# A change to a kernel

A Trainium2 kernel in raw Bass. Each change is traced through the code before it is run; then its result is given, and at the end why.

## The inputs

The reference program's inputs, by name, type and shape:

~~~text
L0_attn_x: float32 [2, 2048, 256]
L0_attn_W_q: float32 [256, 256]
L0_attn_W_k: float32 [256, 256]
L0_attn_W_v: float32 [256, 256]
L0_attn_W_o: float32 [256, 256]
L0_ffn_w_router: float32 [256, 16]
L0_ffn_w_fc: float32 [16, 256, 128]
L0_ffn_w_gate: float32 [16, 256, 128]
L0_ffn_w_proj: float32 [16, 128, 256]
L0_c: float32 [2, 256]
L0_wmod: float32 [256, 1536]
L1_attn_Wq: float32 [256, 256]
L1_attn_Wk: float32 [256, 256]
L1_attn_Wv: float32 [256, 256]
L1_attn_Wo: float32 [256, 256]
L1_ffn_W_qkv: float32 [256, 768]
L1_ffn_b_qkv: float32 [768]
L1_ffn_W_gate: float32 [256, 8]
L1_ffn_b_gate: float32 [8]
L1_ffn_W_experts: float32 [8, 256, 256]
L1_ffn_b_experts: float32 [8, 256]
L1_c: float32 [2, 256]
L1_wmod: float32 [256, 1536]
~~~

## The kernel

This version passes the check below. Parts that the changes do not touch are left out, as marked.

~~~python
from collections import namedtuple
from contextlib import ExitStack
import numpy as np
import concourse.bass as bass
from concourse import mybir
ALU = mybir.AluOpType
ACT = mybir.ActivationFunctionType
AX = mybir.AxisListType
F32 = mybir.dt.float32
BF16 = mybir.dt.bfloat16
F32R = mybir.dt.float32r
I32 = mybir.dt.int32
U32 = mybir.dt.uint32
ds = bass.ds
P = 128
B, T, D = 2, 2048, 256
NH, HD = 16, 16
NT = B * T // P
TPB = T // P
G = 512
TPG = G // P
GPB = T // G
KH = D // P
HG = 4
# ... lines 25 to 27 left out
NPART = 2
NSHIFT = 2
SHIFT0 = 2 * HD
LOROWS = NSHIFT + HD
XROWS = SHIFT0 + LOROWS
HROWS = 64
# ... lines 34 to 38 left out
EPS_LN, EPS_LIN = 1e-5, 1e-6
# ... lines 40 to 43 left out
def allocators(ctx, nc, tag):
    sems = []
    def semaphore(name):
        sems.append(nc.alloc_semaphore(f"{tag}_{name}"))
        return sems[-1]
    def clear():
        if sems:
            nc.clear_and_free_semaphores(sems)
            nc.all_engine_barrier()
    ctx.callback(clear)
    return (lambda name, shape, dt=F32: ctx.enter_context(nc.sbuf_tensor(f"{tag}_{name}", shape, dt)),
            lambda name, shape, dt=F32: ctx.enter_context(nc.psum_tensor(f"{tag}_{name}", shape, dt)),
            semaphore)
def settle(eng, m):
    eng.sem_inc(m.settled, 1)
def group_of(b, q):
    return b * GPB + q
# ... lines 61 to 162 stand in the diff
        stats=sb("ln_stats", [P, TPG, 6]), mv=sb("ln_mv", [P, TPG, 2]), std=sb("ln_std", [P, TPG]),
        rstd=sb("ln_rstd", [P, TPG]), z=sb("ln_z", [P, TPG, D]), hT=sb("ln_hT", [P, ring * KH, G]),
        zT=pb("ln_zT", [P, KH, G]),
        stats_done=sem("ln_stats_done"), var_ready=sem("ln_var_ready"), std_ready=sem("ln_std_ready"),
        rstd_ready=sem("ln_rstd_ready"), z_ready=sem("ln_z_ready"), zT_ready=sem("ln_zT_ready"),
        h_ready=sem("ln_h_ready"))
def ln_stats(nc, dve, m, ln, n, tile):
# ... lines 170 to 174 left out
    for t in range(TPG):
        nc.vector.bn_aggr(ln.mv[:, t], ln.stats[:, t]).then_inc(ln.var_ready, 1)
def ln_normalize(nc, dve, m, ln, n, tile, z_free):
    dve.wait_ge(ln.std_ready, n + 1)
    nc.vector.reciprocal(ln.rstd[:], ln.std[:]).then_inc(ln.rstd_ready, 1)
# ... lines 180 to 182 left out
    for t in range(TPG):
        nc.vector.tensor_scalar(ln.z[:, t], m.x[:, ds(tile + t, 1)].rearrange("p a d -> p (a d)"),
                                ln.mv[:, t, 0:1], ln.rstd[:, t:t + 1], ALU.subtract, ALU.mult).then_inc(ln.z_ready, 1)
def ln_tensor(nc, pe, m, ln, n):
    pe.wait_ge(ln.h_ready, n * KH)
    for t in range(TPG):
        pe.wait_ge(ln.z_ready, n * TPG + t + 1)
        for half in range(KH):
            last = nc.tensor.transpose(ln.zT[:, half, t * P:(t + 1) * P], ln.z[:, t, half * P:(half + 1) * P], m.ident[:])
    last.then_inc(ln.zT_ready, 1)
def ln_root(nc, act, m, ln, n):
    act.wait_ge(ln.var_ready, n * TPG + TPG)
    nc.scalar.activation(ln.std[:], ln.mv[:, :, 1], ACT.Sqrt, bias=m.eps[:, 0:1]).then_inc(ln.std_ready, 1)
def ln_shift(nc, act, m, ln, n, b, layer, which, h_free=lambda: None, slot=0):
    act.wait_ge(ln.zT_ready, n + 1)
    h_free()
    for half in range(KH):
        shift = m.modv[:, layer, 2 * which, half, ds(b, 1)]
        scale = m.modv[:, layer, 2 * which + 1, half, ds(b, 1)]
        dst = ln.hT[:, ds(slot * KH + half, 1)].rearrange("p a n -> p (a n)")
        nc.scalar.activation(dst, ln.zT[:, half], ACT.Identity, bias=shift, scale=scale).then_inc(ln.h_ready, 1)
def split_buffers(ctx, nc, tag):
    sb, pb, sem = allocators(ctx, nc, tag)
    return named(
        whole=sb("sp_whole", [P, 4, G]), parts=sb("sp_parts", [P, 4, NPART, G], F32R),
        whole_ready=sem("sp_whole_ready"), hi_ready=sem("sp_hi_ready"),
        lo_ready=sem("sp_lo_ready"), stored=sem("sp_stored"))
def split_scalar_hi(nc, act, sp, n, a):
    act.wait_ge(sp.whole_ready, n * 4 + a + 1)
    act.wait_ge(sp.stored, n * (16 * 4 * NPART))
    nc.scalar.activation(sp.parts[:, a, 0], sp.whole[:, a], ACT.Copy).then_inc(sp.hi_ready, 1)
def split_vector_lo(nc, dve, sp, n, a):
    dve.wait_ge(sp.hi_ready, n * 4 + a + 1)
    nc.vector.tensor_tensor(sp.parts[:, a, 1], sp.whole[:, a], sp.parts[:, a, 0].bitcast(F32), ALU.subtract).then_inc(sp.lo_ready, 1)
def split_store(sync, io, sp, n, b, q, paired):
    for a in range(4):
        sync.wait_ge(sp.lo_ready, n * 4 + a + 1)
        r = a % 2
        for part, (dram, row0) in enumerate((((io.q_hi, 0), (io.q_lo, NSHIFT)), ((io.k_hi, 0), (io.k_lo, 0)))[a // 2]):
            rows = dram[ds(b, 1)].rearrange("a h c t -> (a h) c t")[:, row0:row0 + HD, ds(q * G, G)]
# ... lines 223 to 226 left out
            sync.dma_start(dst, sp.parts[:, a, part].bitcast(F32)).then_inc(sp.stored, 16)
def store_values(sync, io, va, v_copied, v_stored, n, b, q):
    sync.wait_ge(v_copied, n * 2 + 2)
# ... lines 230 to 235 left out
MAXI = HG * TPG * 2
FIRST = MAXI + 2 * LEAD
CUTS = 32
NQ, NK, NSH = 16 * 6, 16 * 6, 16 * 2 * NSHIFT
def attention_inputs(ctx, nc, tag):
    sb, _, sem = allocators(ctx, nc, tag)
    return named(q=sb("q_sb", [P, QR, PAIRS, G], F32R), k=[sb("k_sb0", [P, PAIRS, T], F32R)],
# ... lines 243 to 247 left out
                 shift_stored=sem("shift_stored"))
def set_shift_rows(nc, k, ai):
    for half in range(2):
        row = half * HROWS + SHIFT0
# ... lines 252 to 258 stand in the diff
        j = k // MAXI
        if k % MAXI == 0:
            pe.wait_ge(ai.q_loaded[j], NQ)
        if k >= 2:
            pe.wait_ge(ai.slot_taken, k - 1)
        pair, tile, part = maximum_parts(k % MAXI)
        for half in range(2):
            rows = slice(half * HROWS, half * HROWS + XROWS)
# ... lines 267 to 278 stand in the diff
        for half in range(2):
            parts = ai.part_max[:, j % 2, :, half].rearrange("p (a c) -> p a c", c=GPB)
            ins = nc.vector.reduce_max(ai.row_max[:, half * PAIRS * TPG:(half + 1) * PAIRS * TPG], parts, AX.X)
        ins.then_inc(ai.rowmax_step, 1)
    elif s == 1:
        dve.wait_ge(ai.rowmax_step, n * 3 + 1)
        nc.vector.tensor_copy(ai.max_parts[:, 0:CUTS // 2], ai.row_max[:]).then_inc(ai.rowmax_step, 1)
    elif s == 2:
# ... lines 287 to 289 left out
    elif s == 3:
# ... lines 291 to 294 left out
def store_shift(eng, io, ai, n, j):
# ... lines 296 to 298 left out
    for part in range(NSHIFT):
        for half in range(2):
# ... lines 301 to 303 left out
            eng.dma_start(dst, src[part:part + 1, half]).then_inc(ai.shift_stored, 16)
def heads_of(dram):
    return dram.rearrange("b (i g p s) c t -> (b i) g s c p t", g=NHG, p=PAIRS, s=2)
def load_queries(eng, io, ai, it, j):
    q_raw, q_hi, q_lo = ai.q[:].bitcast(F32), heads_of(io.q_hi), heads_of(io.q_lo)
    for half in range(2):
        row = half * HROWS
        for row0, rows, dram in ((0, HD, q_hi), (HD, HD, q_hi), (SHIFT0, LOROWS, q_lo)):
            src = dram[ds(it, 1), j // GPB, half].rearrange("a c p t -> (a c) p t")
            eng.dma_start(q_raw[row + row0:row + row0 + rows, j % QR],
                          src[:, :, (j % GPB) * G:(j % GPB + 1) * G]).then_inc(ai.q_loaded[j % QR], 16)
def load_keys(eng, io, ai, k, it, g):
    k_hi, k_lo = heads_of(io.k_hi), heads_of(io.k_lo)
    for half in range(2):
        row = half * HROWS
        for row0, dram in ((0, k_hi), (HD, k_lo), (SHIFT0 + NSHIFT, k_hi)):
            src = dram[ds(it, 1), g, half].rearrange("a c p t -> (a c) p t")
            eng.dma_start(k[:].bitcast(F32)[row + row0:row + row0 + HD], src).then_inc(ai.k_loaded[g % 2], 16)
def store_and_load_ahead(sync, io, ai, va, v_copied, v_stored, sp, paired):
    for q in range(GPB):
        n = GPB + q
        store_values(sync, io, va, v_copied, v_stored, n, 1, q)
        split_store(sync, io, sp, n, 1, q, paired=paired)
        if q == 0:
            sync.wait_ge(sp.stored, GPB * 16 * 4 * NPART)
            load_keys(sync, io, ai, ai.k[0], 0, 0)
# ... lines 330 to 338 stand in the diff
        stored = [sem(f"stored{r}") for r in range(2)]
        PAIRS_OF = B * GPB // 2
        place = lambda i, slot: (2 * i + slot, i // (GPB // 2), i % (GPB // 2) * 2 + slot)
        w_qk = sb("w_qk", [P, KH, 4 * P])
        w_v = sb("w_v", [P, KH, D])
        cos, sin = sb("cos", [P, T]), sb("sin", [P, T])
        prod = sb("prod", [P, 4, G])
# ... lines 346 to 361 stand in the diff
                for a in range(4):
                    sync.wait_ge(lo_ready[slot], i * 4 + a + 1)
                    for part, (dram, row0) in enumerate((((io.q_hi, 0), (io.q_lo, NSHIFT)), ((io.k_hi, 0), (io.k_lo, 0)))[a // 2]):
                        rows = dram[ds(b, 1)].rearrange("a h c t -> (a h) c t")[:, row0:row0 + HD, ds(q * G, G)]
                        dst = rows[:, a % 2 * (HD // 2):(a % 2 + 1) * (HD // 2)]
                        sync.dma_start(dst, parts[:, slot, a, part].bitcast(F32)).then_inc(stored[slot], 16)
            with sync.Fori(0, GPB // 2) as i:
                for slot in range(2):
                    store_group(i, slot)
            for q in range(GPB):
                store_group(GPB // 2 + q // 2, q % 2)
                if q == 0:
                    for slot in range(2):
                        sync.wait_ge(stored[slot], GPB // 2 * 16 * 4 * NPART)
# ... lines 376 to 387 stand in the diff
            pool.wait_ge(ai.rows_set, 2)
            with pool.Fori(0, PAIRS_OF) as i:
                for slot in range(2):
                    n = 2 * i + slot
                    for a in range(4):
# ... lines 393 to 411 stand in the diff
                        dve.wait_ge(whole_ready, n * 4 + 2 * a)
                        for r, (src, by) in enumerate(((0, c), (1, s), (0, s), (1, c))):
                            nc.vector.tensor_tensor(prod[:, r], qk_ps[:, 2 * a + src], by, ALU.mult).then_inc(prod_ready, 1)
                        dve.wait_ge(prod_ready, n * 8 + 4 * a + 4)
# ... lines 416 to 426 stand in the diff
                act.wait_ge(stored[slot], i * (16 * 4 * NPART))
                nc.scalar.activation(parts[:, slot, a, 0], whole[:, slot, a], ACT.Copy).then_inc(hi_ready, 1)
            with act.Fori(0, PAIRS_OF) as i:
                for slot in range(2):
                    n, b, q = place(i, slot)
                    b_next, _ = next_group(b, q)
                    ln_root(nc, act, m, ln, n + 1)
                    for a in range(2):
                        split_hi(i, slot, a)
                    ln_shift(nc, act, m, ln, n + 1, b_next, 0, 0, lambda: act.wait_ge(v_ready, n * 2), 1 - slot)
                    act.wait_ge(v_stored, n * (16 * NHG))
                    for pair in range(2):
                        act.wait_ge(v_ready, n * 2 + pair + 1)
                        dst = va[:, 2 * pair:2 * pair + 2].rearrange("p t (h c) -> p t h c", c=AUG)[:, :, :, 0:HD]
                        src = v_ps[:, 2 * pair:2 * pair + 2].rearrange("p t (h c) -> p t h c", c=HD)
# ... lines 442 to 451 stand in the diff
                    h = ln.hT[:, slot * KH:(slot + 1) * KH]
                    pe.wait_ge(ln.h_ready, n * KH + KH)
                    pe.wait_ge(prod_ready, n * 8)
                    for a in range(4):
                        for kh in range(KH):
                            last = nc.tensor.matmul(qk_ps[:, a], w_qk[:, kh, a * P:(a + 1) * P], h[:, kh],
                                                    start=(kh == 0), stop=(kh == KH - 1))
                        last.then_inc(qk_ready, 1)
                    ln_tensor(nc, pe, m, ln, n + 1)
                    pe.wait_ge(v_copied, n * 2)
                    for t in range(TPG):
                        for kh in range(KH):
                            last = nc.tensor.matmul(v_ps[:, t], h[:, kh, t * P:(t + 1) * P], w_v[:, kh],
                                                    start=(kh == 0), stop=(kh == KH - 1))
# ... lines 466 to 472 stand in the diff
RESULT_AT = 2
ZEROS = 2048
def softmax_attention(nc, m, io, ai, tag, zero_slots=False, last=False):
    with ExitStack() as ctx:
        sb, pb, sem = allocators(ctx, nc, tag)
        q_sb, k_sb = ai.q, [ai.k[0], sb("k_sb1", [P, PAIRS, T], F32R)]
        v_sb = sb("v_sb", [P, 2, TPB, VROW])
        probs = sb("probs", [P, 2, HG, G])
        part_max = ai.part_max
        o_sb = sb("o_sb", [P, G // 32, 32])
        inv = sb("inv", [P, G // 32])
        o_div = sb("o_div", [P, 2, G // 32, HD])
        s_ps = pb("s_ps", [P, SB, G])
        max_ps = pb("max_ps", [P, 2, 2, G])
        o_ps = pb("o_ps", [P, G])
# ... lines 488 to 495 left out
        zeros = sb("zeros", [P, ZEROS])
# ... lines 497 to 502 left out
        block = ctx.enter_context(nc.Block())
# ... lines 504 to 510 left out
        def store_result(eng, n, it, j):
            rows = [att_rows[ds(it, 1), j // GPB, h, j % GPB].rearrange("a i k c -> (a i) k c") for h in range(HG)]
            eng.wait_ge(o_ready, n + 1)
            for h in reversed(range(HG)):
                eng.dma_start(rows[h], o_div[32 * h:32 * h + 32, j % 2]).then_inc(o_stored, 16)
        def load_result(eng, n, it, q):
            rows = io.att_rows[ds(it, 1), q * G:(q + 1) * G].rearrange("a (t p) d -> p (a t) d", p=P)
            dst = m.att[:, ds(it, 1), q * TPG:(q + 1) * TPG].rearrange("p a t d -> p (a t) d")
            eng.wait_ge(o_stored, (n + 1) * 16 * HG)
            eng.dma_start(dst, rows).then_inc(att_loaded, 16)
        @block.sync
        def _(sync):
# ... lines 523 to 552 left out
        def _(pool):
            set_shift_rows(nc, k_sb[1], ai)
            if zero_slots:
                pool.wait_ge(rows_set, 4)
                nc.gpsimd.memset(zeros[:], 0.0).then_inc(zero_ready, 1)
                pool.wait_ge(zero_ready, 1)
                pool.wait_ge(exp_done, KT * HG)
                flat = io.slot_rows.rearrange("(p n) d -> p (n d)", p=P)
                for k in range(SLOTS * D // P // ZEROS):
                    pool.dma_start(flat[:, k * ZEROS:(k + 1) * ZEROS], zeros[:]).then_inc(slots_zeroed, 16)
                pool.wait_ge(slots_zeroed, 16 * (SLOTS * D // P // ZEROS))
            if last:
                out = io.out.rearrange("(t p) d -> p t d", p=P)
                for i in range(B * GPB):
                    att, xs = m.att[:, i // GPB, i % GPB * TPG:(i % GPB + 1) * TPG], m.x[:, i * TPG:(i + 1) * TPG]
                    gate = m.gates[:, 1, 1, i // GPB].unsqueeze(1).broadcast_to([P, TPG, D])
                    pool.wait_ge(att_loaded, (i + 1) * 16)
                    nc.gpsimd.tensor_tensor(att, att, gate, ALU.mult).then_inc(att_scaled, 1)
                    pool.wait_ge(att_scaled, i + 1)
                    nc.gpsimd.tensor_tensor(xs, xs, att, ALU.add).then_inc(x_added, 1)
                    pool.wait_ge(x_added, i + 1)
                    pool.dma_start(out[:, i * TPG:(i + 1) * TPG], xs).then_inc(out_stored, 16)
                pool.wait_ge(out_stored, 16 * B * GPB)
        @block.tensor
        def _(pe):
            def maxima(used, r, j, k, it2):
# ... lines 579 to 586 left out
                pair, tile, part = maximum_parts(k)
                for half in range(2):
                    rows = slice(half * HROWS, half * HROWS + XROWS)
# ... lines 590 to 595 left out
            def scores(n, j, u, h, first=False):
# ... lines 597 to 604 left out
                pair, rows = h // 2, slice(h % 2 * HROWS, h % 2 * HROWS + XROWS)
                nc.tensor.matmul(s_ps[:, (j * EXPS + u * HG + h) % SB], k_sb[j // GPB % 2][rows, pair, u * P:(u + 1) * P],
                                 q_sb[rows, j % QR, pair], start=True, stop=True).then_inc(s_ready, 1)
            def values(n, j, u, it, part):
# ... lines 609 to 615 left out
                cols = slice(part * (G // 2), (part + 1) * (G // 2))
# ... lines 617 to 664 left out
        def _(act):
            def exps(n, j, u, h):
                c = n * EXPS + u * HG + h
                act.wait_ge(s_ready, c + 1)
                nc.scalar.activation(probs[:, u % 2, h], s_ps[:, (j * EXPS + u * HG + h) % SB], ACT.Exp,
                                     scale=float(HD) ** -0.5).then_inc(exp_done, 1)
            with act.Fori(0, NIT) as it:
                for j in range(NB):
                    n = it * NB + j
                    for u in range(KT):
                        for h in range(HG):
                            if h == 0:
                                if j > 0 or u > 1:
                                    act.wait_ge(pv_done, n * KT + u - 1)
                                elif u == 1:
                                    act.wait_ge(pv_done, n * KT)
                            exps(n, j, u, h)
            act.wait_ge(s_ready, NIT * NB * EXPS + 2)
        @block.vector
        def _(dve):
# ... lines 685 to 715 left out
def wo_buffers(ctx, nc, tag, aT_ps=None, y_ps=None):
    sb, pb, sem = allocators(ctx, nc, tag)
    return named(
# ... lines 719 to 721 left out
        w_loaded=sem("wo_w_loaded"), a_ready=sem("wo_a_ready"), a_turned=sem("wo_a_turned"),
# ... lines 723 to 727 left out
        for half in range(KH):
# ... lines 729 to 734 left out
        for kh in range(KH):
# ... lines 736 to 742 left out
    for half in range(KH):
# ... lines 744 to 755 left out
def route_buffers(ctx, nc, tag, E):
    sb, pb, sem = allocators(ctx, nc, tag)
    return named(
        E=E, logits=sb("rt_logits", [P, TPG, E]), mx=sb("rt_mx", [P, TPG]), e=sb("rt_e", [P, TPG, E]),
        tot=sb("rt_tot", [P, TPG]), p=sb("rt_p", [P, TPG, E]), top=sb("rt_top", [P, TPG, 8]),
        idx=sb("rt_idx", [P, TPG, 8], U32), idx_f=sb("rt_idx_f", [P, TPG, 2]), hot=sb("rt_hot", [P, 2, TPG, E]),
# ... lines 762 to 765 left out
def route_vector(nc, dve, m, rt, n, logits_ps, bias=None):
    E = rt.E
    done = [0]
# ... lines 769 to 805 left out
def finish_layer0(nc, m, io):
    with ExitStack() as ctx:
        sb, pb, sem = allocators(ctx, nc, "post0")
        N, S = B * GPB, 2 * TPB
        w, w_gated, w_router = sb("w", [P, KH, D]), sb("w_gated", [P, B, KH, D]), sb("w_router", [P, KH, E0])
        aT, hT = sb("aT", [P, KH, G]), sb("hT", [P, 2, KH, G])
        stats, mv = sb("stats", [P, 2, TPG, 6]), sb("mv", [P, N, TPG, 2])
# ... lines 813 to 818 left out
        top, idx, idx_f = sb("top", [P, TPB, 8]), sb("idx", [P, TPB, 8], U32), sb("idx_f", [P, TPB, 2])
# ... lines 820 to 823 left out
        loaded, w_ready, ones_set = sem("loaded"), sem("w_ready"), sem("ones_set")
        a_turned, aT_copied, y_ready, x_added = sem("a_turned"), sem("aT_copied"), sem("y_ready"), sem("x_added")
        stats_done, var_ready, std_ready, rstd_ready = sem("stats_done"), sem("var_ready"), sem("std_ready"), sem("rstd_ready")
        z_ready, zT_ready, h_ready, logits_ready = sem("z_ready"), sem("zT_ready"), sem("h_ready"), sem("logits_ready")
        shifted, exp_ready, chosen_ready, counted, count_read = sem("shifted"), sem("exp_ready"), sem("chosen_ready"), sem("counted"), sem("count_read")
        step, put_ready, rows_put = sem("step"), sem("put_ready"), [sem(f"rows_put{b}") for b in range(B)]
        ITEMS, RING, IT = B * E0, 4, CAP // P
        rows = sb("rows", [P, RING, IT, D])
# ... lines 832 to 842 left out
        turned, shift_ready, gf_ready, silu_ready, hid_ready = sem("turned"), sem("shift_ready"), sem("gf_ready"), sem("silu_ready"), sem("hid_ready")
        out_ready, y_scaled = sem("out_ready"), sem("y_scaled")
        tiles = lambda dram: dram.rearrange("(e t p) d -> e p t d", e=E0, p=P)
        block = ctx.enter_context(nc.Block())
# ... lines 847 to 878 left out
        def _(pool):
            nc.gpsimd.memset(ones[:], 1.0).then_inc(ones_set, 1)
            for b in range(B):
                pool.wait_ge(put_ready, 2 * b + 2)
                for k in range(2):
                    for t in range(TPB):
                        nc.gpsimd.indirect_dma_start(
                            out=io.slot_rows, out_offset=bass.IndirectOffsetOnAxis(ap=put_at[:, b, k, t:t + 1], axis=0),
                            in_=m.z_all[:, b * TPB + t], in_offset=None,
                            bounds_check=SLOTS - 1, oob_is_err=False).then_inc(rows_put[b], 16)
            for b in range(B):
                pool.wait_ge(rows_put[b], 16 * 2 * TPB)
# ... lines 891 to 1138 left out
def linear_attention(nc, m, io):
    with ExitStack() as ctx:
        sb, pb, sem = allocators(ctx, nc, "lin")
        ln = ln_buffers(ctx, nc, "lin")
        HV = NHH * AUG
        HW = P // HG
        qk_ps = pb("qk_ps", [P, 4, G])
# ... lines 1146 to 1150 left out
        w_qk, w_v = sb("w_qk", [P, KH, 2 * D]), sb("w_v", [P, KH, D])
# ... lines 1152 to 1164 left out
        loaded, ones_set = sem("loaded"), sem("ones_set")
        qk_ready, qk_copied = sem("qk_ready"), sem("qk_copied")
        one_ready, state_read = sem("one_ready"), sem("state_read")
        kv_ready, k_copied, v_copied = sem("kv_ready"), sem("k_copied"), sem("v_copied")
# ... lines 1169 to 1171 left out
        block = ctx.enter_context(nc.Block())
        TB1 = TPB + 1
        @block.sync
        def _(sync):
            sync.dma_start(w_qk[:], io.l1_wqk).then_inc(loaded, 16)
            sync.dma_start(w_v[:], io.l1_wv).then_inc(loaded, 16)
            sync.dma_start(head_of[:], io.head_of).then_inc(loaded, 16)
            sync.dma_start(parity[:], io.parity).then_inc(loaded, 16)
            sync.dma_start(wo.w[:], io.l1_wo).then_inc(loaded, 16)
        @block.gpsimd
        def _(pool):
            nc.gpsimd.memset(va[:].rearrange("p r (h c) -> p (r h) c", c=AUG)[:, :, HD:AUG], 1.0).then_inc(ones_set, 1)
            for tile in range(NT):
                t = tile % TPG
                if t == 0 and tile > 0:
                    pool.wait_ge(row_added, 2 * tile)
                for k in range(2):
                    nc.gpsimd.indirect_dma_start(
                        out=got[:, t, k], out_offset=None, in_=io.slot_out,
                        in_offset=bass.IndirectOffsetOnAxis(ap=m.get_at[:, tile // TPB, k, tile % TPB:tile % TPB + 1], axis=0),
                        bounds_check=SLOTS - 1, oob_is_err=False).then_inc(rows_in[t], 16)
# ... lines 1193 to 1295 left out
        def _(act):
# ... lines 1297 to 1310 left out
            with act.Fori(0, B) as b:
                with act.Fori(0, GPB) as q:
                    n = group_of(b, q)
                    b_next, _ = next_group(b, q)
# ... lines 1315 to 1328 left out
        def _(dve):
# ... lines 1330 to 1404 left out
def project_layer1_ffn(nc, m, io, ai):
    with ExitStack() as ctx:
        sb, pb, sem = allocators(ctx, nc, "ffn1")
        ln, sp, rt = ln_buffers(ctx, nc, "ffn1", ring=2), split_buffers(ctx, nc, "ffn1"), route_buffers(ctx, nc, "ffn1", E1)
# ... lines 1409 to 1420 left out
        qk_ps = pb("qk_ps", [P, 4, G])
        v_ps = pb("v_ps", [P, TPG, D])
        logits_ps = ln.zT[:, 0, 0:TPG * E1].rearrange("p (t e) -> p t e", e=E1)
        combT_ps = ln.zT[0:E1, 1].rearrange("p (t n) -> p t n", n=P)
        loaded, ones_set = sem("loaded"), sem("ones_set")
        qk_ready, v_ready, v_copied, v_stored = sem("qk_ready"), sem("v_ready"), sem("v_copied"), sem("v_stored")
# ... lines 1427 to 1430 left out
        block = ctx.enter_context(nc.Block())
        @block.sync
        def _(sync):
            for dst, src in ((w_qkv, io.w_qkv), (b_qk, io.b_qk), (b_v, io.b_v), (w_gate, io.w_gate1), (b_gate, io.b_gate1),
                             (b_exp, io.b_exp)):
                sync.dma_start(dst[:], src).then_inc(loaded, 16)
            sync.dma_start(w_exp, io.w_exp).then_inc(loaded, 16)
            with sync.Fori(0, GPB) as q:
                store_values(sync, io, va, v_copied, v_stored, q, 0, q)
                split_store(sync, io, sp, q, 0, q, paired=False)
            store_and_load_ahead(sync, io, ai, va, v_copied, v_stored, sp, paired=False)
            sync.wait_ge(v_stored, B * GPB * 16 * NHG)
            sync.wait_ge(sp.stored, B * GPB * 16 * 4 * NPART)
        @block.gpsimd
        def _(pool):
            nc.gpsimd.memset(va[:].rearrange("p t (h c) -> p (t h) c", c=AUG)[:, :, HD:AUG], 1.0).then_inc(ones_set, 1)
            pool.wait_ge(ones_set, 1)
            set_shift_rows(nc, ai.k[0], ai)
        @block.tensor
        def _(pe):
# ... lines 1451 to 1502 left out
        def _(act):
            def high_parts(n, slot):
                for half in range(KH):
                    act.wait_ge(ln.h_ready, n * KH + half + 1)
                    nc.scalar.activation(h_hi[:, ds(slot * KH + half, 1)].rearrange("p a n -> p (a n)"),
                                         ln.hT[:, ds(slot * KH + half, 1)].rearrange("p a n -> p (a n)"), ACT.Copy).then_inc(h_hi_ready, 1)
            act.wait_ge(loaded, 7 * 16)
            act.wait_ge(ones_set, 1)
# ... lines 1511 to 1513 left out
            for kh in range(KH):
                nc.scalar.activation(w_hi[:, kh], w_exp[:, kh], ACT.Copy).then_inc(w_hi_ready, 1)
            act.wait_ge(w_lo_ready, KH)
            with act.Fori(0, B) as b:
                with act.Fori(0, GPB) as q:
                    n = group_of(b, q)
                    b_next, _ = next_group(b, q)
                    route_scalar(nc, act, rt, n)
                    act.wait_ge(sp.lo_ready, n * 4)
                    for a in range(4):
                        act.wait_ge(qk_ready, n * 4 + a + 1)
                        nc.scalar.activation(sp.whole[:, a], qk_ps[:, a], ACT.Identity, bias=b_qk[:, a:a + 1]).then_inc(sp.whole_ready, 1)
# ... lines 1526 to 1529 left out
                    nc.scalar.activation(combT[:], combT_ps, ACT.Copy).then_inc(combT_copied, 1)
# ... lines 1531 to 1534 left out
        def _(dve):
# ... lines 1536 to 1542 left out
            dve.wait_ge(loaded, 7 * 16)
            dve.wait_ge(ones_set, 1)
# ... lines 1545 to 1547 left out
            with dve.Fori(0, B) as b:
                with dve.Fori(0, GPB) as q:
                    n = group_of(b, q)
                    _, tile = next_group(b, q)
                    route_vector(nc, dve, m, rt, n, logits_ps, b_gate[:])
                    low_parts(n)
                    for k in range(2):
                        nc.vector.tensor_tensor(shares[:, k], rt.hot[:, k],
                                                rt.top[:, :, k:k + 1].broadcast_to([P, TPG, E1]), ALU.mult).then_inc(share_ready, 1)
                    dve.wait_ge(share_ready, n * 2 + 2)
                    nc.vector.tensor_tensor(comb[:], shares[:, 0], shares[:, 1], ALU.add).then_inc(comb_ready, 1)
                    dve.wait_ge(v_stored, n * (16 * NHG))
                    for pair in range(2):
# ... lines 1561 to 1565 left out
                        ins.then_inc(v_copied, 1)
# ... lines 1567 to 1570 left out
                    for t in range(TPG):
# ... lines 1572 to 1576 left out
                        nc.vector.tensor_copy(acc[:, t], v_ps[:, t]).then_inc(acc_step, 1)
                        for e in range(E1):
# ... lines 1579 to 1581 left out
                            nc.vector.scalar_tensor_tensor(acc[:, t], qk_ps[:, e // 2, (e % 2) * D:(e % 2 + 1) * D], comb[:, t, e:e + 1],
                                                           acc[:, t], ALU.mult, ALU.add).then_inc(acc_step, 1)
                    dve.wait_ge(acc_step, (n + 1) * TPG * NACC)
                    gate = m.gates[:, 1, 1, ds(b, 1)].broadcast_to([P, TPG, D])
                    nc.vector.tensor_tensor(acc_g[:], acc[:], gate, ALU.mult).then_inc(gated, 1)
                    dve.wait_ge(gated, n + 1)
                    xs = m.x[:, ds(n * TPG, TPG)]
                    nc.vector.tensor_tensor(xs, xs, acc_g[:], ALU.add).then_inc(x_added, 1)
                    dve.wait_ge(x_added, n + 1)
            take_first_maxima(nc, dve, ai, qk_ps)
class State:
    pass
def declare_state(nc, ctx):
# ... lines 1595 to 1601 stand in the diff
    m.iota, m.eps = sb("iota", [P, E0]), sb("eps", [P, 1])
    m.modv = sb("modv", [P, 2, 4, KH, B])
    m.gates = sb("gates", [P, 2, 2, B, D])
    m.top_p = sb("top_p", [P, B, 2, TPB])
    m.get_at = sb("get_at", [P, B, 2, TPB], I32)
    m.chosen = sb("chosen", [P, B, 2, TPB, E0], BF16)
    return m
def build_program(nc, tensors, out):
    dram = lambda name, shape, dt=F32: nc.dram_tensor(name, shape, dt).ap()
    io = named(out=out, **tensors,
               q_hi=dram("q_hi", [B, NH, HD, T]), q_lo=dram("q_lo", [B, NH, LOROWS, T]),
               k_hi=dram("k_hi", [B, NH, HD, T]), k_lo=dram("k_lo", [B, NH, HD, T]),
               shift=dram("shift", [P, CUTS]),
               att_rows=dram("att_rows", [B, T, D]),
               v_rows=dram("v_rows", [B, NHG, P, TPB, VROW]),
# ... lines 1617 to 1623 stand in the diff
            softmax_attention(nc, m, io, ai, "att_l0", zero_slots=True)
        with nc.sbuf_tensor("z_all", [P, NT, D], F32) as z_all:
            m.z_all = z_all
            finish_layer0(nc, m, io)
        linear_attention(nc, m, io)
        with ExitStack() as layer:
            ai = attention_inputs(layer, nc, "att_in1")
            project_layer1_ffn(nc, m, io, ai)
            with nc.sbuf_tensor("att1", [P, B, TPB, D], F32) as att:
                m.att = att
                softmax_attention(nc, m, io, ai, "att_l1", last=True)
def host_layout(inputs):
    f = lambda name: np.ascontiguousarray(inputs[name])
    halves = lambda w: np.ascontiguousarray(w.reshape(KH, P, -1).transpose(1, 0, 2))
    pairs = lambda w: w.reshape(NH, HD // 2, 2, D).transpose(2, 0, 1, 3).reshape(D, D)
# ... lines 1639 to 1642 left out
    out = {
# ... lines 1644 to 1665 left out
        "iota": np.tile(np.arange(E0, dtype=np.float32), (P, 1)),
# ... lines 1667 to 1682 left out
~~~

## The check

Each version is built for the chip and then run in the instruction-level simulator with its race detector on. The run must end, and the outputs must be finite and agree with the reference within bounds. A version can fail by a data race, a semaphore race, a deadlock, NaN or inf, wrong values, a read of memory that it has not written, or a refusal by the build. The simulator fills memory that was never written with NaN and refuses most reads of bytes that still belong to an earlier tile. The race detector takes semaphore waits and drains, with what follows from them, as order. Queue order serves between TensorE's matmuls and transposes, except in the row-tile case below; on another engine it does not order a compute instruction's write after an earlier compute instruction's read, whatever the distance. It also counts as data races, when nothing orders them, two engines on one PSUM bank and 32-partition quadrant, reads included; two matmuls from different row tiles of one tiling mode into one bank and quadrant; and two Pool instructions in which different Q7 cores both read or both write the same 16 partitions, the cores being counted from each operand's start partition. A wait on an engine's compute instruction covers its earlier compute instructions. Most reads of SBUF or PSUM bytes last written under another tensor's name are refused, padding included.

## Change 1, to the kernel above

~~~diff
--- before.py
+++ after.py
@@ -61,102 +61,6 @@
 def next_group(b, q):
     n = (group_of(b, q) + 1) % (B * GPB)
     return n // GPB, n * TPG
-def load_and_modulate(nc, m, io):
-    with ExitStack() as ctx:
-        sb, pb, sem = allocators(ctx, nc, "mod")
-        wmod = sb("wmod", [P, 2, KH, 6 * D])
-        cT = sb("cT", [P, 2, KH, B])
-        sig = sb("sig", [P, 2, KH, B])
-        cs = sb("cs", [P, 2 * KH * B])
-        cs_rows = sb("cs_rows", [P, 2 * KH * B, P])
-        gsign = sb("gsign", [P, 2, 2 * B * D])
-        no_shift = sb("no_shift", [B * NH, NSHIFT, T])
-        cols = pb("mod_cols", [P, 512])
-        rows = pb("mod_rows", [P, 2 * B, 512])
-        consts_loaded, c_loaded, w_loaded = sem("consts_loaded"), sem("c_loaded"), sem("w_loaded")
-        c_exp, c_step, silu_ready, rows_ready = sem("c_exp"), sem("c_step"), sem("silu_ready"), sem("rows_ready")
-        cols_done, gates_done, mod_step = sem("cols_done"), sem("gates_done"), sem("mod_step")
-        no_shift_set, no_shift_stored = sem("no_shift_set"), sem("no_shift_stored")
-        block = ctx.enter_context(nc.Block())
-        @block.sync
-        def _(sp):
-            sp.dma_start(cT[:], io.c_t).then_inc(c_loaded, 16)
-            sp.dma_start(wmod[:, 0], io.wmod[:, 0]).then_inc(w_loaded, 16)
-            sp.dma_start(wmod[:, 1], io.wmod[:, 1]).then_inc(w_loaded, 16)
-            xt = io.x.rearrange("(t p) d -> p t d", p=P)
-            sp.dma_start(m.ident[:], io.ident).then_inc(consts_loaded, 16)
-            sp.dma_start(m.triu[:], io.triu).then_inc(consts_loaded, 16)
-            sp.dma_start(m.iota[:], io.iota).then_inc(consts_loaded, 16)
-            for b in range(B):
-                sp.dma_start(m.x[:, b * TPB:(b + 1) * TPB], xt[:, b * TPB:(b + 1) * TPB]).then_inc(m.x_loaded[b], 16)
-        @block.gpsimd
-        def _(pool):
-            nc.gpsimd.memset(no_shift[:], 0.0).then_inc(no_shift_set, 1)
-            pool.wait_ge(no_shift_set, 1)
-            pool.dma_start(io.q_lo.rearrange("b h r t -> (b h) r t")[:, 0:NSHIFT], no_shift[:]).then_inc(no_shift_stored, 16)
-            pool.wait_ge(no_shift_stored, 16)
-        @block.scalar
-        def _(act):
-            act.wait_ge(c_loaded, 16)
-            nc.scalar.activation(sig[:], cT[:], ACT.Exp, scale=-1.0).then_inc(c_exp, 1)
-        @block.tensor
-        def _(pe):
-            pe.wait_ge(silu_ready, 2)
-            pe.wait_ge(w_loaded, 32)
-            last = None
-            for layer in range(2):
-                for v, idx in enumerate((0, 1, 3, 4)):
-                    for half in range(KH):
-                        o = ((layer * 4 + v) * KH + half) * B
-                        for kh in range(KH):
-                            c0 = idx * D + half * P
-                            k0 = (layer * KH + kh) * B
-                            last = nc.tensor.matmul(cols[:, o:o + B], wmod[:, layer, kh, c0:c0 + P],
-                                                    cs[:, k0:k0 + B], start=(kh == 0), stop=(kh == KH - 1))
-            last.then_inc(cols_done, 1)
-            for layer in range(2):
-                for v, idx in enumerate((2, 5)):
-                    for b in range(B):
-                        o = b * D
-                        for kh in range(KH):
-                            last = nc.tensor.matmul(rows[:, layer * 2 + v, o:o + D],
-                                                    cs_rows[:, (layer * KH + kh) * B + b, :],
-                                                    wmod[:, layer, kh, idx * D:(idx + 1) * D],
-                                                    start=(kh == 0), stop=(kh == KH - 1))
-            last.then_inc(rows_ready, 1)
-        @block.vector
-        def _(dve):
-            dve.wait_ge(c_exp, 1)
-            sg = sig[:].rearrange("p a b c -> p (a b c)")
-            nc.vector.tensor_scalar(sg, sg, 1.0, None, ALU.add).then_inc(c_step, 1)
-            dve.wait_ge(c_step, 1)
-            nc.vector.reciprocal(sg, sg).then_inc(c_step, 1)
-            dve.wait_ge(c_step, 2)
-            nc.vector.tensor_tensor(cs[:], sg, cT[:].rearrange("p a b c -> p (a b c)"), ALU.mult).then_inc(silu_ready, 1)
-            dve.wait_ge(silu_ready, 1)
-            nc.vector.tensor_copy(cs_rows[:], cs[:].unsqueeze(2).broadcast_to([P, 2 * KH * B, P])).then_inc(silu_ready, 1)
-            dve.wait_ge(consts_loaded, 48)
-            nc.vector.tensor_copy(m.ident_b[:], m.ident[:])
-            nc.vector.tensor_copy(m.triu_b[:], m.triu[:])
-            nc.vector.memset(m.eps[:], EPS_LN)
-            dve.wait_ge(cols_done, 1)
-            cv = cols[:, 0:16 * B].rearrange("p (l v r) -> p l v r", l=2, v=4)
-            mv = m.modv[:].rearrange("p l v h b -> p l v (h b)")
-            for v in (0, 2):
-                nc.vector.tensor_copy(mv[:, :, v], cv[:, :, v])
-                nc.vector.tensor_scalar(mv[:, :, v + 1], cv[:, :, v + 1], 1.0, None, ALU.add)
-            dve.wait_ge(rows_ready, 1)
-            for layer in range(2):
-                rv = rows[:, layer * 2:layer * 2 + 2].rearrange("p a n -> p (a n)")
-                gv = m.gates[:, layer].rearrange("p a b d -> p (a b d)")
-                nc.vector.tensor_scalar(gsign[:, layer], rv, 0.0, 2.0, ALU.is_ge, ALU.mult).then_inc(mod_step, 1)
-                dve.wait_ge(mod_step, 3 * layer + 1)
-                nc.vector.tensor_scalar(gsign[:, layer], gsign[:, layer], -1.0, None, ALU.add).then_inc(mod_step, 1)
-                dve.wait_ge(mod_step, 3 * layer + 2)
-                nc.vector.tensor_tensor(gv, rv, gsign[:, layer], ALU.mult).then_inc(mod_step, 1)
-                dve.wait_ge(mod_step, 3 * layer + 3)
-                nc.vector.scalar_tensor_tensor(gv, gv, 0.25, gsign[:, layer], ALU.max, ALU.mult).then_inc(gates_done, 1)
-            dve.wait_ge(gates_done, 2)
 def ln_buffers(ctx, nc, tag, ring=1):
     sb, pb, sem = allocators(ctx, nc, tag)
     return named(
@@ -252,7 +156,7 @@
         nc.gpsimd.memset(k[:].bitcast(F32)[row:row + NSHIFT], -1.0).then_inc(ai.rows_set, 1)
 def maximum_parts(k):
     return k // (TPG * GPB), k // GPB % TPG, k % GPB
-def first_maxima(nc, pe, ai, ps):
+def first_maxima(nc, pe, ai, ps, beside=lambda k: None):
     pe.wait_ge(ai.rows_set, 2)
     pe.wait_ge(ai.k_loaded[0], NK)
     for k in range(FIRST):
@@ -267,12 +171,14 @@
             last = nc.tensor.matmul(ps[:, k % 2 * 2 + half], ai.q[rows, j, pair, tile * P:(tile + 1) * P],
                                     ai.k[0][rows, pair, part * G:(part + 1) * G], start=True, stop=True)
         last.then_inc(ai.slot_ready, 1)
-def take_first_maxima(nc, dve, ai, ps):
+        beside(k)
+def take_first_maxima(nc, dve, ai, ps, beside=lambda k: None):
     for k in range(FIRST):
         dve.wait_ge(ai.slot_ready, k + 1)
         nc.vector.reduce_max(ai.part_max[:, k // MAXI, k % MAXI], ps[:, k % 2 * 2:k % 2 * 2 + 2], AX.X).then_inc(ai.slot_taken, 1)
         if k >= MAXI:
             row_maxima(nc, dve, ai, 0, 0, k - MAXI, MAXI)
+        beside(k)
 def row_maxima(nc, dve, ai, n, j, s, taken):
     if s == 0:
         dve.wait_ge(ai.slot_taken, taken)
@@ -330,9 +236,19 @@
         else:
             load_queries(sync, io, ai, 0, q - 1)
     store_shift(sync, io, ai, 0, 0)
+MOD_AT = (0, 20)
 def project_layer0(nc, m, io, ai):
     with ExitStack() as ctx:
         sb, pb, sem = allocators(ctx, nc, "qkv0")
+        wmod = sb("wmod", [P, KH, 6 * D])
+        cT, sig, cs = sb("cT", [P, 2, KH, B]), sb("sig", [P, 2, KH, B]), sb("cs", [P, 2 * KH * B])
+        c_loaded, shift_loaded, wmod_loaded, wmod_used = sem("c_loaded"), sem("shift_loaded"), sem("wmod_loaded"), sem("wmod_used")
+        c_exp, c_step, silu_ready, first_cols, cols_done = sem("c_exp"), sem("c_step"), sem("silu_ready"), sem("first_cols"), sem("cols_done")
+        first_modv, rows_ready, rows_copied, gate_step = sem("first_modv"), sem("rows_ready"), sem("rows_copied"), sem("gate_step")
+        no_shift_set, no_shift_stored = sem("no_shift_set"), sem("no_shift_stored")
+        x_loaded = [sem(f"x_loaded{r}") for r in range(3)]
+        ident_loaded, consts_loaded, wqk_loaded, wv_loaded = sem("ident_loaded"), sem("consts_loaded"), sem("wqk_loaded"), sem("wv_loaded")
+        rope_loaded = [sem(f"rope_loaded{r}") for r in range(2)]
         ln = ln_buffers(ctx, nc, "qkv0", ring=2)
         whole, parts = sb("whole", [P, 2, 4, G]), sb("parts", [P, 2, 4, NPART, G], F32R)
         whole_ready, hi_ready, lo_ready = sem("whole_ready"), sem("hi_ready"), [sem(f"lo_ready{r}") for r in range(2)]
@@ -346,16 +262,28 @@
         va = sb("va", [P, TPG, NH * AUG])
         qk_ps = pb("qk_ps", [P, 4, G])
         v_ps = pb("v_ps", [P, TPG, D])
-        loaded, ones_set = sem("loaded"), sem("ones_set")
+        ones_set = sem("ones_set")
         qk_ready, v_ready, v_copied, v_stored = sem("qk_ready"), sem("v_ready"), sem("v_copied"), sem("v_stored")
         prod_ready = sem("prod_ready")
+        cols = ln.zT[:, :, 0:8 * B].rearrange("p l (v h b) -> p l v h b", v=4, h=KH)
+        gate_rows = v_ps[:].rearrange("p t d -> p (t d)")
+        gsign = prod[:].rearrange("p r n -> p (r n)").rearrange("p (l n) -> p l n", l=2)
+        zeros = whole[0:B * NH, 1].rearrange("p a n -> p (a n)")
+        x_tiles = io.x.rearrange("(t p) d -> p t d", p=P)
         block = ctx.enter_context(nc.Block())
         @block.sync
         def _(sync):
-            sync.dma_start(w_qk[:], io.l0_wqk).then_inc(loaded, 16)
-            sync.dma_start(w_v[:], io.l0_wv).then_inc(loaded, 16)
-            sync.dma_start(cos[:], io.cos).then_inc(loaded, 16)
-            sync.dma_start(sin[:], io.sin).then_inc(loaded, 16)
+            sync.dma_start(cT[:], io.c_t).then_inc(c_loaded, 16)
+            sync.dma_start(wmod[:, :, 0:2 * D], io.wmod[:, 0, :, 0:2 * D]).then_inc(shift_loaded, 16)
+            sync.dma_start(w_qk[:], io.l0_wqk).then_inc(wqk_loaded, 16)
+            sync.dma_start(w_v[:], io.l0_wv).then_inc(wv_loaded, 16)
+            sync.dma_start(m.x[:, TPG:2 * TPG], x_tiles[:, TPG:2 * TPG]).then_inc(x_loaded[1], 16)
+            sync.dma_start(cos[:, G:T], io.cos[:, G:T]).then_inc(rope_loaded[1], 16)
+            sync.dma_start(sin[:, G:T], io.sin[:, G:T]).then_inc(rope_loaded[1], 16)
+            sync.dma_start(m.x[:, 2 * TPG:NT], x_tiles[:, 2 * TPG:NT]).then_inc(x_loaded[2], 16)
+            sync.dma_start(m.triu[:], io.triu).then_inc(consts_loaded, 16)
+            sync.dma_start(m.iota[:], io.iota).then_inc(consts_loaded, 16)
+            sync.dma_start(wmod[:, :, 2 * D:6 * D], io.wmod[:, 0, :, 2 * D:6 * D]).then_inc(wmod_loaded, 16)
             def store_group(i, slot):
                 n, b, q = place(i, slot)
                 store_values(sync, io, va, v_copied, v_stored, n, b, q)
@@ -376,12 +304,18 @@
                     load_keys(sync, io, ai, ai.k[0], 0, 0)
                 else:
                     load_queries(sync, io, ai, 0, q - 1)
+            sync.wait_ge(wmod_used, 1)
+            sync.dma_start(wmod[:], io.wmod[:, 1]).then_inc(wmod_loaded, 16)
             store_shift(sync, io, ai, 0, 0)
             sync.wait_ge(v_stored, B * GPB * 16 * NHG)
             for slot in range(2):
                 sync.wait_ge(stored[slot], PAIRS_OF * 16 * 4 * NPART)
         @block.gpsimd
         def _(pool):
+            nc.gpsimd.memset(zeros, 0.0).then_inc(no_shift_set, 1)
+            pool.wait_ge(no_shift_set, 1)
+            for part in range(NSHIFT):
+                pool.dma_start(io.q_lo.rearrange("b h r t -> (b h) r t")[:, part], zeros).then_inc(no_shift_stored, 16)
             nc.gpsimd.memset(va[:].rearrange("p t (h c) -> p (t h) c", c=AUG)[:, :, HD:AUG], 1.0).then_inc(ones_set, 1)
             pool.wait_ge(ones_set, 1)
             set_shift_rows(nc, ai.k[0], ai)
@@ -393,19 +327,50 @@
                         pool.wait_ge(hi_ready, n * 4 + a + 1)
                         nc.gpsimd.tensor_tensor(parts[:, slot, a, 1], whole[:, slot, a], parts[:, slot, a, 0].bitcast(F32),
                                                 ALU.subtract).then_inc(lo_ready[slot], 1)
+            done = 0
+            for layer in range(2):
+                g, s = m.gates[:, layer].rearrange("p a b d -> p (a b d)"), gsign[:, layer]
+                pool.wait_ge(rows_copied, layer + 1)
+                nc.gpsimd.tensor_scalar(s, g, 0.0, 2.0, ALU.is_ge, ALU.mult).then_inc(gate_step, 1)
+                pool.wait_ge(gate_step, done + 1)
+                nc.gpsimd.tensor_scalar(s, s, -1.0, None, ALU.add).then_inc(gate_step, 1)
+                pool.wait_ge(gate_step, done + 2)
+                nc.gpsimd.tensor_tensor(g, g, s, ALU.mult).then_inc(gate_step, 1)
+                pool.wait_ge(gate_step, done + 3)
+                nc.gpsimd.tensor_scalar(g, g, 0.25, None, ALU.max).then_inc(gate_step, 1)
+                pool.wait_ge(gate_step, done + 4)
+                nc.gpsimd.tensor_tensor(g, g, s, ALU.mult).then_inc(gate_step, 1)
+                pool.wait_ge(gate_step, done + 5)
+                done += 5
         @block.vector
         def _(dve):
-            dve.wait_ge(m.x_loaded[0], 16)
+            sg = sig[:].rearrange("p a b c -> p (a b c)")
+            nc.vector.memset(m.eps[:], EPS_LN).then_inc(c_step, 1)
+            dve.wait_ge(c_exp, 1)
+            nc.vector.tensor_scalar(sg, sg, 1.0, None, ALU.add).then_inc(c_step, 1)
+            dve.wait_ge(c_step, 2)
+            nc.vector.reciprocal(sg, sg).then_inc(c_step, 1)
+            dve.wait_ge(c_step, 3)
+            nc.vector.tensor_tensor(cs[:], sg, cT[:].rearrange("p a b c -> p (a b c)"), ALU.mult).then_inc(silu_ready, 1)
+            dve.wait_ge(x_loaded[0], 16)
             ln_stats(nc, dve, m, ln, 0, 0)
             ln_normalize(nc, dve, m, ln, 0, 0, lambda: None)
-            dve.wait_ge(loaded, 64)
-            dve.wait_ge(m.x_loaded[1], 16)
+            dve.wait_ge(first_cols, 1)
+            nc.vector.tensor_copy(m.modv[:, 0, 0], cols[:, 1, 0]).then_inc(first_modv, 1)
+            nc.vector.tensor_scalar(m.modv[:, 0, 1], cols[:, 1, 1], 1.0, None, ALU.add).then_inc(first_modv, 1)
+            dve.wait_ge(ident_loaded, 16)
+            dve.wait_ge(consts_loaded, 32)
+            nc.vector.tensor_copy(m.ident_b[:], m.ident[:])
+            nc.vector.tensor_copy(m.triu_b[:], m.triu[:])
+            dve.wait_ge(no_shift_stored, 16 * NSHIFT)
             with dve.Fori(0, PAIRS_OF) as i:
                 for slot in range(2):
                     n, b, q = place(i, slot)
                     _, tile = next_group(b, q)
+                    dve.wait_ge(x_loaded[1 + slot], 16)
                     ln_stats(nc, dve, m, ln, n + 1, tile)
                     ln_normalize(nc, dve, m, ln, n + 1, tile, lambda: None)
+                    dve.wait_ge(rope_loaded[slot], 32)
                     c, s = cos[:, ds(q * G, G)], sin[:, ds(q * G, G)]
                     for a in range(2):
                         dve.wait_ge(qk_ready, n * 4 + 2 * a + 2)
@@ -416,11 +381,28 @@
                         dve.wait_ge(lo_ready[slot], i * 4)
                         nc.vector.tensor_tensor(whole[:, slot, 2 * a], prod[:, 0], prod[:, 1], ALU.subtract).then_inc(whole_ready, 1)
                         nc.vector.tensor_tensor(whole[:, slot, 2 * a + 1], prod[:, 2], prod[:, 3], ALU.add).then_inc(whole_ready, 1)
-            take_first_maxima(nc, dve, ai, qk_ps)
+            def take_columns(k):
+                if k in (MOD_AT[0] + 10, MOD_AT[1] + 14):
+                    layer, v0 = (0, 2) if k < MOD_AT[1] else (1, 0)
+                    dve.wait_ge(cols_done, layer + 1)
+                    for v in range(v0, 4):
+                        if v % 2:
+                            nc.vector.tensor_scalar(m.modv[:, layer, v], cols[:, layer, v], 1.0, None, ALU.add)
+                        else:
+                            nc.vector.tensor_copy(m.modv[:, layer, v], cols[:, layer, v])
+            take_first_maxima(nc, dve, ai, qk_ps, take_columns)
         @block.scalar
         def _(act):
+            act.dma_start(m.x[:, 0:TPG], x_tiles[:, 0:TPG]).then_inc(x_loaded[0], 16)
+            act.dma_start(m.ident[:], io.ident).then_inc(ident_loaded, 16)
+            act.dma_start(cos[:, 0:G], io.cos[:, 0:G]).then_inc(rope_loaded[0], 16)
+            act.dma_start(sin[:, 0:G], io.sin[:, 0:G]).then_inc(rope_loaded[0], 16)
+            act.wait_ge(c_loaded, 16)
+            nc.scalar.activation(sig[:], cT[:], ACT.Exp, scale=-1.0).then_inc(c_exp, 1)
             act.wait_ge(ones_set, 1)
+            act.wait_ge(c_step, 1)
             ln_root(nc, act, m, ln, 0)
+            act.wait_ge(first_modv, 2)
             ln_shift(nc, act, m, ln, 0, 0, 0, 0)
             def split_hi(i, slot, a):
                 act.wait_ge(whole_ready, (2 * i + slot) * 4 + a + 1)
@@ -442,10 +424,55 @@
                         nc.scalar.activation(dst, src, ACT.Copy).then_inc(v_copied, 1)
                     for a in range(2, 4):
                         split_hi(i, slot, a)
+            for layer in range(2):
+                act.wait_ge(rows_ready, layer + 1)
+                nc.scalar.activation(m.gates[:, layer].rearrange("p a b d -> p (a b d)"), gate_rows, ACT.Copy).then_inc(rows_copied, 1)
         @block.tensor
         def _(pe):
+            def columns(layer, v, half, bank):
+                c0, k0 = (0, 1, 3, 4)[v] * D + half * P, layer * KH
+                for kh in range(KH):
+                    last = nc.tensor.matmul(cols[:, bank, v, half], wmod[:, kh, c0:c0 + P], cs[:, (k0 + kh) * B:(k0 + kh + 1) * B],
+                                            start=(kh == 0), stop=(kh == KH - 1))
+                return last
+            def gates(layer, v, b):
+                o, c0 = (v * B + b) * D, (2, 5)[v] * D
+                for kh in range(KH):
+                    k = (layer * KH + kh) * B + b
+                    last = nc.tensor.matmul(gate_rows[:, o:o + D], cs[:, k:k + 1].broadcast_to([P, P]), wmod[:, kh, c0:c0 + D],
+                                            start=(kh == 0), stop=(kh == KH - 1))
+                return last
+            def modulate(k):
+                for layer, v0 in ((0, 2), (1, 0)):
+                    i, ncols = k - MOD_AT[layer], (4 - v0) * KH
+                    if i == 0:
+                        pe.wait_ge(wmod_loaded, 16 * (layer + 1))
+                        if layer == 0:
+                            pe.wait_ge(ln.h_ready, (B * GPB + 1) * KH)
+                            pe.wait_ge(v_copied, B * GPB * 2)
+                        else:
+                            pe.wait_ge(rows_copied, 1)
+                    if 0 <= i < ncols:
+                        last = columns(layer, v0 + i // KH, i % KH, layer)
+                        if i == ncols - 1:
+                            last.then_inc(cols_done, 1)
+                    elif ncols <= i < ncols + 2 * B:
+                        last = gates(layer, (i - ncols) // B, (i - ncols) % B)
+                        if i == ncols + 2 * B - 1:
+                            last.then_inc(rows_ready, 1)
+                            if layer == 0:
+                                pe.sem_inc(wmod_used, 1)
+            pe.wait_ge(silu_ready, 1)
+            pe.wait_ge(shift_loaded, 16)
+            for v in range(2):
+                for half in range(KH):
+                    last = columns(0, v, half, 1)
+            last.then_inc(first_cols, 1)
+            pe.wait_ge(ident_loaded, 16)
+            pe.wait_ge(first_modv, 2)
             ln_tensor(nc, pe, m, ln, 0)
-            pe.wait_ge(loaded, 64)
+            pe.wait_ge(wqk_loaded, 16)
+            pe.wait_ge(wv_loaded, 16)
             with pe.Fori(0, B * GPB // 2) as i:
                 for slot in range(2):
                     n = 2 * i + slot
@@ -466,7 +493,7 @@
                         if t % 2:
                             last.then_inc(v_ready, 1)
             pe.wait_ge(prod_ready, B * GPB * 8)
-            first_maxima(nc, pe, ai, qk_ps)
+            first_maxima(nc, pe, ai, qk_ps, modulate)
 NG = NHG
 KT = TPB
 SB = 3
@@ -1595,7 +1622,6 @@
     sb, _, sem = allocators(ctx, nc, "all")
     m = State()
     m.settled = sem("settled")
-    m.x_loaded = [sem(f"x_loaded{b}") for b in range(B)]
     m.x = sb("x_res", [P, NT, D])
     m.ident, m.ident_b = sb("ident", [P, P]), sb("ident_b", [P, P], BF16)
     m.triu, m.triu_b = sb("triu", [P, P]), sb("triu_b", [P, P], BF16)
@@ -1617,7 +1643,6 @@
                slot_rows=dram("slot_rows", [SLOTS, D]), slot_out=dram("slot_out", [SLOTS, D]))
     with ExitStack() as ctx:
         m = declare_state(nc, ctx)
-        load_and_modulate(nc, m, io)
         with ExitStack() as layer:
             ai = attention_inputs(layer, nc, "att_in0")
             project_layer0(nc, m, io, ai)
~~~

### Trace

1. The diff in order.
- `load_and_modulate` and `m.x_loaded` go. With them go the waits on the x loads, constants, gates and zero rows.
- `first_maxima` and `take_first_maxima` gain a `beside(k)` hook.
- `project_layer0` gains `wmod [P,KH,6D]` (12 KiB), `cT`, `sig`, `cs` and about 24 semaphores. `cols` is a view of `ln.zT`, `gate_rows` of `v_ps`, `gsign` of `prod`, `zeros` of `whole[0:32, 1]`.
- Sync and ACT load x, ident, cos and sin in pieces. Sync reloads `wmod` after `wmod_used`.
- Pool stores zeros to `q_lo` and later finishes the gates. DVE computes silu, the first `modv` and the later columns. ACT does Exp and copies gate rows. PE gains `columns`, `gates` and `modulate`.

2. Start-up chain. ACT waits `c_loaded` 16, and Exp increments `c_exp`. DVE's memset of eps takes `c_step` to 1, the add to 2 (waited), the reciprocal to 3 (waited), and then `cs` increments `silu_ready`. ACT's wait for `c_step` 1 can be met only by the memset, the first DVE instruction. PE waits `silu_ready` and `shift_loaded`, then writes `cols[:, 1, 0:2]`. The largest column read is D+P+P = 512 = 2D, inside the first load. DVE waits `first_cols`; both PE (before `ln_tensor`) and ACT (before `ln_shift`) wait `first_modv` 2. DVE's `ln_normalize(0)` needs only `ln_root`, which stands ahead of ACT's `first_modv` wait. There is no cycle.

3. Are x and rope covered? Trip i=0: slot 0 normalises tiles 4..7 after `x_loaded[1]`, and slot 1 tiles 8..11 after `x_loaded[2]`. Trip i=1 slot 0 uses tiles 12..15, already behind the slot 1 wait. The last trip wraps to tile 0, loaded under `x_loaded[0]`. Cos at q=0 needs `rope_loaded[0]` = 32, two DMAs; q=1 waits `rope_loaded[1]` 32; q=2 at i=1 slot 0 follows that wait on the same engine. Every full count is the sum of its DMAs, so partial increments cannot satisfy a wait.

4. Zero rows. `zeros` is 32 partitions by 4*512 = 2048 = T. Pool waits `no_shift_set`, then two DMAs bring 32. DVE's `wait_ge(no_shift_stored, 16 * NSHIFT)` stands before its first write of `whole`. Sync's later read of `q_lo` follows `lo_ready`, which follows `hi_ready`, `whole_ready` and DVE's wait. That orders the DRAM access too.

5. PSUM. `ln.zT` is 2 banks, `qk_ps` 4, `v_ps` 2: eight. In `modulate` at k=0 PE waits `h_ready` (8+1)*2 = 18, so ACT's last zT read is over, and `v_copied` 16, so v_ps is free. k=0..3 write zT bank 0 and `cols_done` becomes 1; DVE reads at k=10. k=4..7 write v_ps, two outputs per bank. k=20..27 write zT bank 1, k=28..31 write v_ps again after `rows_copied` 1, and DVE reads bank 1 at k=34. Each start=True group finishes its two kh trips before the next one clears the bank's bits, and only bits are cleared, so finished sums stay. The maxima's row-tile matmuls use qk_ps banks only. No bank is shared by two engines at once.

6. Does k=34 exist? FIRST = 32 + 2*LEAD, with LEAD left out; `row_maxima` has steps 0..3 from k=32, which makes 36 the natural minimum. DVE at k=34 waits `cols_done` 2, issued by PE at k=27, while PE needs of DVE only `slot_taken` k-1. No cycle here.

7. Gates. `cs[:, k:k+1].broadcast_to([P, P])` is a step-0 stationary operand in SBUF, with every output row alike, matching the old `cs_rows`. Offset (v*B+b)*D matches `(a b d)`. Pool takes sign, abs, max 0.25, times sign, the same arithmetic as before, with a wait between all five steps: 5, then 10. Its operands are all SBUF. `gsign` overlays `prod`: Pool has passed `hi_ready` 32, hence `whole_ready` 32, so DVE's reads of prod are complete.

8. The reload of `wmod`. Readers in `modulate`: layer 0 columns at k=0..3, and gates at k=4..7, whose moving operand is `wmod[:, kh, c0:c0 + D]`. Writer: `sync.dma_start(wmod[:], io.wmod[:, 1])`. Sync's only gate is `sync.wait_ge(wmod_used, 1)`. At k=7, i=7=ncols+2*B-1, PE runs `last.then_inc(rows_ready, 1)` and then `pe.sem_inc(wmod_used, 1)`. What does that increment prove? The completion signal of the last matmul is `rows_ready`, which only ACT awaits. `wmod_used` comes from a standalone semaphore operation with no drain and no wait on `rows_ready` before it. The Trainium skill's PSUM page says semaphore operations run on the sequencer, which waits for earlier instructions to be dispatched, not completed, so such an increment is no completion signal. The last waits PE passed before it are `slot_taken` and the load waits, which concern DVE and DMA, not the gate matmuls.

9. Is there another path from those matmuls to sync? Sync's preceding waits are stored, v_copied and lo_ready for groups up to 7, all older than first_maxima. ACT's `rows_copied` goes to Pool and PE (k=20), not sync. `slot_ready` goes to DVE. So the DMA's write of wmod columns 5D..6D is unordered against PE's read of them at k=7. The load side is sound: PE passed `wmod_loaded` 16 and `shift_loaded` before the increment, so the two DMA writes are ordered.

10. Remaining places. SBUF in this scope sums to roughly 190 KiB against 208, with QR and AUG left out. Sync issues q and k loads before waiting on `wmod_used`, so PE reaches k=7, and no hang arises. `modv` writes at k=34 precede the k=35 row maximum on DVE. `triu` and `iota` loads are awaited by DVE at 32.

11. Weighing. Values, deadlock, PSUM and the start-up reads close by the lines quoted. One access stays open: the second load of `wmod` over bytes the layer 0 gate matmuls read, ordered only by a sequencer-side `pe.sem_inc`. The race should be reported there on every schedule if that increment carries only what the sequencer has waited for. The doubt is whether the detector lets it cover earlier matmuls. The forecast is a data race.

Verdict before the run: it fails with a data race (chance of passing: 42 in 100).

### Result

The version failed with a data race.

~~~text
RaceCondition: Single-core race (core 0)
WRITE(qkv0_wmod) without proper synchronization with prior op READ(qkv0_wmod) which is PE instruction #231, but this WRITE is only synchronized with PE instructions through #230. The current op is SDMA packets on HWDGE queue of SP (qSPDynamicHW) engines 0,1,2,3,4,5,6,7,8,9,10,11,12,13,14,15 (#131 on engine 0).
Prior Instruction I-1121 :  PE Matmult out=[dt.float32@qkv0_v_ps_set+256:[[1024, 128], [1, 256]]] in=[dt.float32@qkv0_wmod_set+512:[[3072, 128], [1, 256]], dt.float32@qkv0_cs_set+1:[[8, 128], [0, 128]]] start_tensor_calc=True stop_tensor_calc=False tile_size=(128, 128) tile_position=(0, 0) 
Current Instruction I-289 :  SP DMACopy wait:S[qkv0_wmod_used]>=1 out=[dt.float32@qkv0_wmod_set:[[3072, 128], [1, 3072]]] in=[dt.float32@in_wmod_set+3072:[[6144, 128], [1, 3072]]] queue=qSPDynamicHW mode=Copy oob_is_err=True cce_op=AluOpType.bypass single_packet=False ant_dge_precooked=True  update:S[qkv0_wmod_loaded]+=16
~~~

## Trying a fix

Step 8 found it: I-289 waits on `wmod_used`, while PE #231 is `gates(0, 0, 1)` at k=5 (`wmod`+512, `cs`+1). The order through #230 likely comes from `slot_taken`. Sync needs the gate matmuls' completion; `rows_ready` already carries it, so `wmod_used` goes.

~~~diff
--- before.py
+++ after.py
@@ -243,5 +243,5 @@
         wmod = sb("wmod", [P, KH, 6 * D])
         cT, sig, cs = sb("cT", [P, 2, KH, B]), sb("sig", [P, 2, KH, B]), sb("cs", [P, 2 * KH * B])
-        c_loaded, shift_loaded, wmod_loaded, wmod_used = sem("c_loaded"), sem("shift_loaded"), sem("wmod_loaded"), sem("wmod_used")
+        c_loaded, shift_loaded, wmod_loaded = sem("c_loaded"), sem("shift_loaded"), sem("wmod_loaded")
         c_exp, c_step, silu_ready, first_cols, cols_done = sem("c_exp"), sem("c_step"), sem("silu_ready"), sem("first_cols"), sem("cols_done")
         first_modv, rows_ready, rows_copied, gate_step = sem("first_modv"), sem("rows_ready"), sem("rows_copied"), sem("gate_step")
@@ -305,5 +305,5 @@
                 else:
                     load_queries(sync, io, ai, 0, q - 1)
-            sync.wait_ge(wmod_used, 1)
+            sync.wait_ge(rows_ready, 1)
             sync.dma_start(wmod[:], io.wmod[:, 1]).then_inc(wmod_loaded, 16)
             store_shift(sync, io, ai, 0, 0)
@@ -461,6 +461,4 @@
                         if i == ncols + 2 * B - 1:
                             last.then_inc(rows_ready, 1)
-                            if layer == 0:
-                                pe.sem_inc(wmod_used, 1)
             pe.wait_ge(silu_ready, 1)
             pe.wait_ge(shift_loaded, 16)
~~~

`rows_ready` reaches 1 when the last layer 0 gate matmul completes, which covers every earlier PE read of `wmod`. The second increment needs `wmod_loaded` 32, hence the reload that follows sync's wait, so it is ordered after that wait and cannot race. PE reaches k=7 on loads sync has already issued, so no cycle forms. What remains is a fault that this race hid, in the later columns or the gates. A pass is likely. Chance of passing: 83 in 100.

The patched version passed the check.

The run confirms that waiting on `rows_ready` closes the race and that no second fault showed in the check; the patched version was not run on a chip. The patch cures the fault: sync now waits for the gate matmuls' completion, with no order beyond what the reload needs. It gives up no part of the change, only the spare semaphore. The try's reading of `slot_taken` is marked likely, and no run tested it alone.

## Why change 1 failed

The deciding rule is in the Trainium skill's PSUM page: a sequencer instruction's increment follows dispatch, not completion, while an increment attached to an engine instruction follows its completion. Before the change no such order was needed: `wmod` held both layers, each loaded once, and nothing overwrote it. A chip is exposed too: the reload can overwrite weights still to be read, giving wrong gates (not run).

The trace in hindsight. Step 8 decided it: a standalone `pe.sem_inc` is no completion signal for the gate matmuls.

Step 8 is false where it says the `slot_taken` waits "concern DVE and DMA, not the gate matmuls". At k=7 the wait for 6 reaches back through DVE and `slot_ready` to PE's maxima of k=5, so the columns and the gate matmul group of k=4 are covered. Step 9 names only the read at k=7 as unordered; those of k=5 and k=6 are open as well, and the message names one of k=5.

The first result settles step 11's doubt about the detector. The pass of the patched version bears out steps 2 to 7 as far as the check reaches. Step 6's figure of 36 and step 10's space sum rest on left-out values.

To carry over. When a buffer reload is released by a standalone `sem_inc` after matmuls, check which matmuls PE had already waited for, directly or through another engine. An increment attached to the last reading matmul or a later one, or one on a drain, signals that the reads are complete; a standalone one does not, unless PE has waited for those matmuls or drained first.
